# Retiming the per-piece schedule of the SAGE pass: flush points of the cell sums on the tensor engine, and the steps of the auxiliary group's load, selection and matmul

A Trainium2 kernel in raw Bass, reviewed for correctness before it was run.

## The reference

~~~python
import numpy as np
import jax
import jax.numpy as jnp
def _softmax(x, axis=-1):
    return jax.nn.softmax(x, axis=axis)
def _gelu(x):
    return jax.nn.gelu(x, approximate=True)
def _silu(x):
    return jax.nn.silu(x)
def _sigmoid(x):
    return jax.nn.sigmoid(x)
def _layernorm(x, axis=-1, eps=1e-05):
    m = jnp.mean(x, axis=axis, keepdims=True)
    v = jnp.var(x, axis=axis, keepdims=True)
    return (x - m) / jnp.sqrt(v + eps)
def _scatter_add(tgt, idx, src, axis=0):
    return tgt.at[idx].add(src)
def _segment_sum(src, seg, n):
    return jax.ops.segment_sum(src, seg, n)
kernel_name = 'mk_gnn_resnorm_d4_gnn_r8_66adf8'
def setup_inputs(seed: int=0):
    np.random.seed(seed)
    _w = jnp.asarray
    def _rec_inputs():
        import jax
        import jax.numpy as jnp
        _gk = jax.random.key(seed)
        x = -0.0005121 + 1.001 * jax.random.normal(jax.random.fold_in(_gk, 1), (6250, 64), jnp.float32)
        _s = jax.random.randint(jax.random.fold_in(_gk, 2), (100000,), 0, 6250, jnp.int32)
        _d = jax.random.randint(jax.random.fold_in(_gk, 3), (100000,), 0, 6250, jnp.int32)
        _loop = jnp.arange(6250, dtype=jnp.int32)
        src = jnp.concatenate([_s, _d, _loop])
        dst = jnp.concatenate([_d, _s, _loop])
        _o = jnp.argsort(dst, stable=True)
        src = src[_o]
        dst = dst[_o]
        edge_attr_16 = 0.000196303 + 1.00016 * jax.random.normal(jax.random.fold_in(_gk, 11), (206250, 16), jnp.float32)
        edge_attr_64 = 4.59472e-05 + 1.00006 * jax.random.normal(jax.random.fold_in(_gk, 12), (206250, 64), jnp.float32)
        edge_weight = jax.random.uniform(jax.random.fold_in(_gk, 14), (206250,), jnp.float32, 0.0, 0.999998)
        return (x, src, dst, edge_attr_16, edge_attr_64, edge_weight)
    x, src, dst, edge_attr_16, edge_attr_64, edge_weight = _rec_inputs()
    def _L0_gnn_setup():
        import jax, jax.numpy as jnp
        import numpy as np
        N, E, D, EA = (6250, 200000, 64, 16)
        def _glorot(key, shape):
            fan_in, fan_out = (shape[0], shape[1])
            lim = (6.0 / (fan_in + fan_out)) ** 0.5
            return jax.random.uniform(key, shape, jnp.float32, -lim, lim)
        def _sage_conv(x, src, dst, ea, Wl, bl, Wr):
            msg = jax.nn.relu(x[src] + ea)
            s = jax.ops.segment_sum(msg, dst, num_segments=N)
            cnt = jax.ops.segment_sum(jnp.ones((msg.shape[0],), msg.dtype), dst, num_segments=N)
            agg = s / jnp.maximum(cnt, 1.0)[:, None]
            return agg @ Wl + bl + x @ Wr
        key = jax.random.key(seed)
        ks = jax.random.split(key, 16)
        inp = {'x': jax.random.normal(ks[0], (N, D), jnp.float32), 'edge_index': jax.random.randint(ks[1], (2, E), 0, N, jnp.int32), 'edge_attr': jax.random.normal(ks[2], (E, EA), jnp.float32), 'emb_ea': jax.random.normal(ks[3], (EA, D), jnp.float32)}
        for i in range(3):
            inp[f'Wl{i}'] = _glorot(ks[4 + 3 * i], (D, D))
            inp[f'bl{i}'] = jnp.zeros((D,), jnp.float32)
            inp[f'Wr{i}'] = _glorot(ks[5 + 3 * i], (D, D))
        return inp
    _L0_gnn_all = _L0_gnn_setup()
    _L0_gnn_in = {k: v for k, v in _L0_gnn_all.items() if k in ('emb_ea', 'Wl0', 'bl0', 'Wr0', 'Wl1', 'bl1', 'Wr1', 'Wl2', 'bl2', 'Wr2')}
    del _L0_gnn_all
    def _L1_gnn_setup():
        import jax, jax.numpy as jnp
        import numpy as np
        N_NODES = 6250
        N_EDGES = 100000
        D = 64
        def _wgin_layer(x, src, dst, edge_weight, W1, W2):
            msg = edge_weight[:, None] * x[src]
            agg = jax.ops.segment_sum(msg, dst, num_segments=x.shape[0])
            h = jax.nn.relu(agg @ W1.T)
            return h @ W2.T
        key = jax.random.key(seed)
        ks = jax.random.split(key, 7)
        x = jax.random.normal(ks[0], (N_NODES, D), dtype=jnp.float32)
        edge_index = jax.random.randint(ks[1], (2, N_EDGES), 0, N_NODES, dtype=jnp.int64)
        edge_weight = jax.random.uniform(ks[2], (N_EDGES,), dtype=jnp.float32)
        scale = 1.0 / np.sqrt(D)
        W1_0 = jax.random.normal(ks[3], (D, D), dtype=jnp.float32) * scale
        W2_0 = jax.random.normal(ks[4], (D, D), dtype=jnp.float32) * scale
        W1_1 = jax.random.normal(ks[5], (D, D), dtype=jnp.float32) * scale
        W2_1 = jax.random.normal(ks[6], (D, D), dtype=jnp.float32) * scale
        return {'x': x, 'edge_index': edge_index, 'edge_weight': edge_weight, 'W1_0': W1_0, 'W2_0': W2_0, 'W1_1': W1_1, 'W2_1': W2_1}
    _L1_gnn_all = _L1_gnn_setup()
    _L1_gnn_in = {k: v for k, v in _L1_gnn_all.items() if k in ('W1_0', 'W2_0', 'W1_1', 'W2_1')}
    del _L1_gnn_all
    def _L2_gnn_setup():
        import jax, jax.numpy as jnp
        import numpy as np
        N_NODES = 12500
        key = jax.random.key(seed)
        k1, k2, k3 = jax.random.split(key, 3)
        E, D = (156250, 64)
        edge_index = jax.random.randint(k1, (2, E), 0, N_NODES, dtype=jnp.int64)
        x = jax.random.normal(k2, (N_NODES, D), dtype=jnp.float32)
        W = jax.random.normal(k3, (E, D), dtype=jnp.float32)
        return {'edge_index': edge_index, 'x': x, 'W': W}
    _L2_gnn_all = _L2_gnn_setup()
    _L2_gnn_in = {k: v for k, v in _L2_gnn_all.items() if k in ()}
    del _L2_gnn_all
    def _L3_gnn_setup():
        import jax, jax.numpy as jnp
        import numpy as np
        H, C = (8, 8)
        NEG_SLOPE = 0.2
        def _leaky_relu(x):
            return jnp.where(x > 0, x, NEG_SLOPE * x)
        def _gat_layer(x, src, dst, W, a_src, a_dst, b):
            N = x.shape[0]
            h = (x @ W.T).reshape(N, H, C)
            alpha_s = jnp.einsum('nhc,hc->nh', h, a_src)
            alpha_d = jnp.einsum('nhc,hc->nh', h, a_dst)
            e = _leaky_relu(alpha_s[src] + alpha_d[dst])
            e_max = jax.ops.segment_max(e, dst, num_segments=N)
            e_exp = jnp.exp(e - e_max[dst])
            denom = jax.ops.segment_sum(e_exp, dst, num_segments=N)
            alpha = e_exp / denom[dst]
            msg = alpha[:, :, None] * h[src]
            out = jax.ops.segment_sum(msg, dst, num_segments=N)
            return out.reshape(N, H * C) + b
        key = jax.random.key(seed)
        ks = jax.random.split(key, 14)
        N, E = (12500, 200000)
        inp = {'x': jax.random.normal(ks[0], (N, 64), dtype=jnp.float32), 'edge_index': jax.random.randint(ks[1], (2, E), 0, N, dtype=jnp.int64)}
        s = 0.1
        for i, tag in enumerate(['1', '2', '3']):
            k0, k1, k2 = (ks[2 + 4 * i], ks[3 + 4 * i], ks[4 + 4 * i])
            inp['W' + tag] = jax.random.normal(k0, (H * C, 64), dtype=jnp.float32) * s
            inp['as' + tag] = jax.random.normal(k1, (H, C), dtype=jnp.float32) * s
            inp['ad' + tag] = jax.random.normal(k2, (H, C), dtype=jnp.float32) * s
            inp['b' + tag] = jnp.zeros((H * C,), dtype=jnp.float32)
        return inp
    _L3_gnn_all = _L3_gnn_setup()
    _L3_gnn_in = {k: v for k, v in _L3_gnn_all.items() if k in ('W1', 'as1', 'ad1', 'b1', 'W2', 'as2', 'ad2', 'b2', 'W3', 'as3', 'ad3', 'b3')}
    del _L3_gnn_all
    return {'x': x, 'src': src, 'dst': dst, 'edge_attr_16': edge_attr_16, 'edge_attr_64': edge_attr_64, 'edge_weight': edge_weight, 'L0_gnn_emb_ea': _L0_gnn_in['emb_ea'], 'L0_gnn_Wl0': _L0_gnn_in['Wl0'], 'L0_gnn_bl0': _L0_gnn_in['bl0'], 'L0_gnn_Wr0': _L0_gnn_in['Wr0'], 'L0_gnn_Wl1': _L0_gnn_in['Wl1'], 'L0_gnn_bl1': _L0_gnn_in['bl1'], 'L0_gnn_Wr1': _L0_gnn_in['Wr1'], 'L0_gnn_Wl2': _L0_gnn_in['Wl2'], 'L0_gnn_bl2': _L0_gnn_in['bl2'], 'L0_gnn_Wr2': _L0_gnn_in['Wr2'], 'L1_gnn_W1_0': _L1_gnn_in['W1_0'], 'L1_gnn_W2_0': _L1_gnn_in['W2_0'], 'L1_gnn_W1_1': _L1_gnn_in['W1_1'], 'L1_gnn_W2_1': _L1_gnn_in['W2_1'], 'L3_gnn_W1': _L3_gnn_in['W1'], 'L3_gnn_as1': _L3_gnn_in['as1'], 'L3_gnn_ad1': _L3_gnn_in['ad1'], 'L3_gnn_b1': _L3_gnn_in['b1'], 'L3_gnn_W2': _L3_gnn_in['W2'], 'L3_gnn_as2': _L3_gnn_in['as2'], 'L3_gnn_ad2': _L3_gnn_in['ad2'], 'L3_gnn_b2': _L3_gnn_in['b2'], 'L3_gnn_W3': _L3_gnn_in['W3'], 'L3_gnn_as3': _L3_gnn_in['as3'], 'L3_gnn_ad3': _L3_gnn_in['ad3'], 'L3_gnn_b3': _L3_gnn_in['b3']}
def reference(x, src, dst, edge_attr_16, edge_attr_64, edge_weight, L0_gnn_emb_ea, L0_gnn_Wl0, L0_gnn_bl0, L0_gnn_Wr0, L0_gnn_Wl1, L0_gnn_bl1, L0_gnn_Wr1, L0_gnn_Wl2, L0_gnn_bl2, L0_gnn_Wr2, L1_gnn_W1_0, L1_gnn_W2_0, L1_gnn_W1_1, L1_gnn_W2_1, L3_gnn_W1, L3_gnn_as1, L3_gnn_ad1, L3_gnn_b1, L3_gnn_W2, L3_gnn_as2, L3_gnn_ad2, L3_gnn_b2, L3_gnn_W3, L3_gnn_as3, L3_gnn_ad3, L3_gnn_b3):
    import jax
    import jax.numpy as jnp
    def _L0_gnn_ref(x, edge_index, edge_attr, emb_ea, Wl0, bl0, Wr0, Wl1, bl1, Wr1, Wl2, bl2, Wr2):
        import jax, jax.numpy as jnp
        import numpy as np
        N, E, D, EA = (6250, 200000, 64, 16)
        def _glorot(key, shape):
            fan_in, fan_out = (shape[0], shape[1])
            lim = (6.0 / (fan_in + fan_out)) ** 0.5
            return jax.random.uniform(key, shape, jnp.float32, -lim, lim)
        def _sage_conv(x, src, dst, ea, Wl, bl, Wr):
            msg = jax.nn.relu(x[src] + ea)
            s = jax.ops.segment_sum(msg, dst, num_segments=N)
            cnt = jax.ops.segment_sum(jnp.ones((msg.shape[0],), msg.dtype), dst, num_segments=N)
            agg = s / jnp.maximum(cnt, 1.0)[:, None]
            return agg @ Wl + bl + x @ Wr
        src, dst = (edge_index[0], edge_index[1])
        ea = edge_attr @ emb_ea
        x = jax.nn.relu(_sage_conv(x, src, dst, ea, Wl0, bl0, Wr0))
        x = jax.nn.relu(_sage_conv(x, src, dst, ea, Wl1, bl1, Wr1))
        x = _sage_conv(x, src, dst, ea, Wl2, bl2, Wr2)
        return x
    def _L1_gnn_ref(x, edge_index, edge_weight, W1_0, W2_0, W1_1, W2_1):
        import jax, jax.numpy as jnp
        import numpy as np
        N_NODES = 6250
        N_EDGES = 100000
        D = 64
        def _wgin_layer(x, src, dst, edge_weight, W1, W2):
            msg = edge_weight[:, None] * x[src]
            agg = jax.ops.segment_sum(msg, dst, num_segments=x.shape[0])
            h = jax.nn.relu(agg @ W1.T)
            return h @ W2.T
        src = edge_index[0]
        dst = edge_index[1]
        x = _wgin_layer(x, src, dst, edge_weight, W1_0, W2_0)
        x = _wgin_layer(x, src, dst, edge_weight, W1_1, W2_1)
        norm = jnp.linalg.norm(x, axis=1, keepdims=True)
        return x / jnp.maximum(norm, 1e-12)
    def _L2_gnn_ref(edge_index, x, W):
        import jax, jax.numpy as jnp
        import numpy as np
        N_NODES = 12500
        target = edge_index[1]
        messages = x[target] * W
        aggr = jax.ops.segment_sum(messages, target, num_segments=x.shape[0])
        return aggr
    def _L3_gnn_ref(x, edge_index, W1, as1, ad1, b1, W2, as2, ad2, b2, W3, as3, ad3, b3):
        import jax, jax.numpy as jnp
        import numpy as np
        H, C = (8, 8)
        NEG_SLOPE = 0.2
        def _leaky_relu(x):
            return jnp.where(x > 0, x, NEG_SLOPE * x)
        def _gat_layer(x, src, dst, W, a_src, a_dst, b):
            N = x.shape[0]
            h = (x @ W.T).reshape(N, H, C)
            alpha_s = jnp.einsum('nhc,hc->nh', h, a_src)
            alpha_d = jnp.einsum('nhc,hc->nh', h, a_dst)
            e = _leaky_relu(alpha_s[src] + alpha_d[dst])
            e_max = jax.ops.segment_max(e, dst, num_segments=N)
            e_exp = jnp.exp(e - e_max[dst])
            denom = jax.ops.segment_sum(e_exp, dst, num_segments=N)
            alpha = e_exp / denom[dst]
            msg = alpha[:, :, None] * h[src]
            out = jax.ops.segment_sum(msg, dst, num_segments=N)
            return out.reshape(N, H * C) + b
        N = x.shape[0]
        loops = jnp.arange(N, dtype=edge_index.dtype)
        src = jnp.concatenate([edge_index[0], loops])
        dst = jnp.concatenate([edge_index[1], loops])
        x = jax.nn.relu(_gat_layer(x, src, dst, W1, as1, ad1, b1))
        x = jax.nn.relu(_gat_layer(x, src, dst, W3, as3, ad3, b3))
        return _gat_layer(x, src, dst, W2, as2, ad2, b2)
    edge_index = jnp.stack([src, dst])
    x = _layernorm(x + _L0_gnn_ref(x, edge_index, edge_attr_16, L0_gnn_emb_ea, L0_gnn_Wl0, L0_gnn_bl0, L0_gnn_Wr0, L0_gnn_Wl1, L0_gnn_bl1, L0_gnn_Wr1, L0_gnn_Wl2, L0_gnn_bl2, L0_gnn_Wr2), axis=-1)
    x = _layernorm(x + _L1_gnn_ref(x, edge_index, edge_weight, L1_gnn_W1_0, L1_gnn_W2_0, L1_gnn_W1_1, L1_gnn_W2_1), axis=-1)
    x = _layernorm(x + _L2_gnn_ref(edge_index, x, edge_attr_64), axis=-1)
    x = _layernorm(x + _L3_gnn_ref(x, edge_index, L3_gnn_W1, L3_gnn_as1, L3_gnn_ad1, L3_gnn_b1, L3_gnn_W2, L3_gnn_as2, L3_gnn_ad2, L3_gnn_b2, L3_gnn_W3, L3_gnn_as3, L3_gnn_ad3, L3_gnn_b3), axis=-1)
    return x
_drawn_inputs = setup_inputs
def setup_inputs(seed=0):
    import zlib
    import numpy as np
    out = dict(_drawn_inputs(seed))
    spreads = {'L0_gnn_bl0': (0.0, 0.443),
     'L0_gnn_bl1': (0.0, 0.323),
     'L0_gnn_bl2': (0.0, 0.281),
     'L3_gnn_b1': (0.0, 0.307),
     'L3_gnn_b2': (0.0, 0.1),
     'L3_gnn_b3': (0.0, 0.1)}
    factors = {'edge_weight': 200.0,
     'L3_gnn_as1': 5.349,
     'L3_gnn_ad1': 200.0,
     'L3_gnn_as2': 200.0,
     'L3_gnn_ad2': 200.0,
     'L3_gnn_as3': 64.0,
     'L3_gnn_ad3': 200.0}
    for name, (base, spread) in spreads.items():
        noise = np.random.default_rng([zlib.crc32(name.encode()), seed]).standard_normal(out[name].shape)
        drawn = base * np.exp(spread * noise) if base else spread * noise
        out[name] = jnp.asarray(drawn.astype(out[name].dtype))
    for name, factor in factors.items():
        out[name] = (out[name] * factor).astype(out[name].dtype)
    return out
~~~

## The kernel before

This version passed the check below.

Parts that the change does not touch are left out, as marked.

~~~python
import itertools
import numpy as np
import concourse.bass as bass
from concourse import mybir
from concourse.alu_op_type import AluOpType as ALU
from contextlib import ExitStack
F32 = mybir.dt.float32
B16 = mybir.dt.bfloat16
I32 = mybir.dt.int32
ACT = mybir.ActivationFunctionType
AX = mybir.AxisListType.X
N, E, D, EA, H, C = 6250, 206250, 64, 16, 8, 8
P = 128
G = 7
GE = G * P
NG = -(-E // GE)
EP = NG * GE
CH = 512
NCH = -(-(N + 64) // CH)
NP = NCH * CH
TC = CH // P
WIN = 32
SUB = P // H
NSUB = WIN // SUB
R = 3
RR = 6
ROW = D + H
BIG = float(2 ** 50)
EPS = 1e-5
SLOPE = 0.2
PARTS = 3
PART = NG // PARTS
TS = NP // P
GB = 4
SL = 112
MW = 120
NBK = 46
PC = 4
NPC = TS // PC
PW = D + 4
UB = 6
LEAD = 2
GR = 12
QUAD = P // WIN
QUADS = [QUAD, G - QUAD]
BLOADS = 16 * (1 + len(QUADS))
AHEAD = 3
SAGE_BLOCKS, SAGE_GROUPS = 33, 3
GC = 13
NGC = TS // GC
assert TS == PC * NPC and TS == GC * NGC and NG == PARTS * PART and 2 * NG <= 512
assert N * 2521 < 1 << 24 and all(n * 2521 >> 17 == n // TS for n in range(N))
assert NG - GB * NBK == NBK + 1 and NG == (GB + SAGE_GROUPS) * SAGE_BLOCKS
assert NBK % UB and SAGE_BLOCKS % UB and RR == UB and RR % R == 0 and RR * (NG // RR) < NG
def ds(start, size):
    return bass.ds(start, size)
# ... lines 57 to 82 left out
def build(nc, A, out):
    ctx = ExitStack()
    with ctx:
        def sb(name, shape, dt=F32):
            return ctx.enter_context(nc.sbuf_tensor(name, shape, dt))
        def sem(name):
            return Sem(ctx.enter_context(nc.semaphore(name)))
        def dram(name, shape):
            return nc.dram_tensor(name, shape, F32, kind="Internal").ap()
# ... lines 92 to 98 left out
        X = sb("X", [P, NP // P, D])
# ... lines 100 to 150 left out
        Y = sb("Y", [P, TS, D])
# ... lines 152 to 156 left out
        U = sb("U", [H, 2, WIN])
        V = sb("V", [H, 2, WIN])
# ... lines 159 to 185 left out
        NBL = len(blocks)
# ... lines 187 to 196 left out
        GT = GB * G
# ... lines 198 to 212 left out
        scores = ctx.enter_context(nc.psum_tensor("scores", [P, 1024], F32))
        scores2 = ctx.enter_context(nc.psum_tensor("scores2", [P, 1024], F32))
        bank = {i: ctx.enter_context(nc.psum_tensor(f"bank{i}", [P, 512], F32)) for i in [4, 5, 6, 7]}
# ... lines 216 to 567 left out
                        settle(ve, nc.vector.memset(shift[:], 0.0))
                    def window(g, k, start):
                        settle(ve, next_window(ve, g))
                        settle(ve, nc.vector.tensor_tensor(base_col[:], first[:, ds(g, 1)], shift[:], ALU.add))
                        settle(ve, nc.vector.tensor_tensor(stcol[:], part[:], base_col[:], ALU.add))
                        settle(ve, nc.vector.tensor_scalar(bufB[0][0:WIN, :], bufA[0][0:WIN, :].bitcast(I32), stcol[0:WIN, :],
                                                           None, ALU.is_equal))
                        nc.vector.tensor_scalar(subcol[:], subnode[:], base_col[:], -BIG, ALU.add, ALU.mult).then_inc(token_vector_scalar.handle, 1)
                        ve.wait_ge(token_scalar_vector.handle, 1)
                        ve.sem_clear(token_scalar_vector.handle)
                        for n in range(NSUB):
                            for h in range(2):
                                part_cols = slice(h * 512, min(GE, (h + 1) * 512))
                                last = nc.vector.tensor_tensor_reduce(
                                    out=far[n][:, part_cols], in0=scores[:, part_cols],
                                    in1=far[n][:, part_cols], scale=1.0, scalar=-3.0e38, op0=ALU.subtract,
                                    op1=ALU.max, accum_out=submax2[:, n, h:h + 1])
                        settle(ve, last)
                        settle(ve, nc.vector.tensor_reduce(submax[:], submax2[:], AX, ALU.max))
                        nc.vector.tensor_tensor(subpick[:], bc(submax[:], [P, NSUB, SUB], 2),
                                                     bc(pick[:], [P, NSUB, SUB], 1), ALU.mult).then_inc(token_vector_tensor.handle, 1)
                        ve.wait_ge(token_tensor_vector.handle, 1)
                        ve.sem_clear(token_tensor_vector.handle)
                        start = nc.s_assert_within(start, 0, N, skip_runtime_bounds_check_because="a window starts at or below the last destination")
                        m = xT[0:H, ds(start, WIN)]
                        a = auxT[0:H, ds(start, WIN)]
                        nc.vector.tensor_copy(adw[:], a)
                        settle(ve, nc.vector.tensor_tensor(U[:, 0, :], m, a, ALU.add))
                        settle(ve, nc.vector.tensor_tensor(m, m, bank[6][0:H, 0:WIN], ALU.max))
                        settle(ve, nc.vector.tensor_tensor(U[:, 1, :], m, a, ALU.add))
                        settle(ve, nc.vector.scalar_tensor_tensor(V[:], U[:], SLOPE, U[:], ALU.mult, ALU.max))
                        nc.vector.tensor_tensor(dif[:], V[:, 0, :], V[:, 1, :], ALU.subtract).then_inc(token_vector_tensor.handle, 1)
                        ve.wait_ge(token_tensor_vector.handle, 1)
                        ve.sem_clear(token_tensor_vector.handle)
                        ed = bank[4][:, 0:G * 2 * H].rearrange("p (j v) -> p j v", v=2 * H)
                        settle(ve, nc.vector.tensor_tensor(z[:], rows[0][:, :, D:ROW], ed[:, :, 0:H], ALU.add))
                        settle(ve, nc.vector.scalar_tensor_tensor(z[:], z[:], SLOPE, z[:], ALU.mult, ALU.max))
                        settle(ve, nc.vector.tensor_tensor(z[:], z[:], ed[:, :, H:2 * H], ALU.subtract))
                        nc.vector.tensor_scalar(z[:], z[:], 0.0, None, ALU.min).then_inc(token_vector_scalar.handle, 1)
                        ve.wait_ge(token_scalar_vector.handle, 1)
                        ve.sem_clear(token_scalar_vector.handle)
                        nc.vector.tensor_tensor(msg[0][:, :, 0:D].rearrange("p j (h c) -> p j h c", c=C),
                                                     rows[0][:, :, 0:D].rearrange("p j (h c) -> p j h c", c=C),
                                                     bc(msg[0][:, :, D:ROW], [P, G, H, C], 3), ALU.mult).then_inc(token_vector_tensor.handle, 1)
                        ve.wait_ge(token_tensor_vector.handle, 1)
                        ve.sem_clear(token_tensor_vector.handle)
                        w = accT[0:ROW, ds(start, WIN)]
                        settle(ve, nc.vector.tensor_tensor(w, w, bank[5][0:ROW, 64:64 + WIN], ALU.mult))
                        settle(ve, nc.vector.tensor_tensor(w, w, bank[5][0:ROW, 0:WIN], ALU.add))
                    def closing(g):
                        nc.vector.memset(base_col[:], 0.0).then_inc(f_done.handle, 1)
                    further(ve, group, window, closing)
        def over_blocks(body, B):
            for b in range(UB):
                body(b, b, 0)
            def rest(fori):
                with fori(1, B // UB) as it:
                    for u in range(UB):
                        body(it * UB + u, u, it)
                for b in range(UB * (B // UB), B):
                    body(b, b % UB, b // UB)
            return rest
        def after(b, u, it, n):
            return b + n, (u + n) % UB, it + (u + n) // UB
        def laps(per, u, it, j, ring):
            k = per * u + j
            return k % ring, it * (per * UB // ring) + k // ring
        def wait(engine, *pairs):
            some = [(s, c) for s, c in pairs if due(c)]
            for s, c in some:
                engine.wait_ge(s.handle, s.at(c))
            if some:
                engine.sem_inc(s_passed.handle, 1)
        def sage_pass(name, table, nodes, B, per, first_pass=False):
            g0, n1 = GB * B, NG - GB * B
            width = D + 1 if first_pass else D
            attr_ring = attr_first if first_pass else attr_later
            AR = len(attr_ring)
            ea_banks = [bank[0]] if first_pass else [bank[0], bank[1]]
            at_plain = [1] if per == 1 else [1, 5, 9]
            flush = [3, 7, 12]
            at_bin = [1, 4, 7, 10]
            at_aux = [0, 3, 6, 8, 11]
            assert len(at_plain) == per and n1 - per * B in (0, 1)
            spare = list(range(per * B, n1))
            pieces = NPC * B
            cellf = [c.rearrange("p (k w) -> p k w", w=PW) for c in cells]
            payf = [c.rearrange("p (k w) -> p k w", w=PW) for c in pays]
            lo16 = [c.bitcast(B16).rearrange("p (k w) -> p k w", w=2 * PW)[0:SL, :, 2 * D + 1:2 * D + 2] for c in pays]
            binf = [c.rearrange("p (j w) -> p j w", w=PW) for c in pay]
            spread, adj_sum = bank[2], bank[4]
            joint = [bank[3]] if first_pass else [bank[3], bank[4]]
            sums = [bank[5]] if first_pass else [bank[5], bank[7]]
            JR, SR = len(joint), len(sums)
            plain_sum = bank[6][0:width, 0:WIN]
            aux_sum = bank[7][D:P, 0:WIN]
            rank_sum = bank[1][:, 0:TS]
            stored = bins[0:NBK * SL * TS, :].rearrange("(b p t) w -> b p (t w)", p=SL, t=TS)
            def acc_of(b, j):
                return (per + 1) * b + j
            def spot(b, u, it, i, n):
                return (*after(b, u, it, (i + n) // NPC), (i + n) % NPC)
            def binned_ahead(b):
                return first_pass and not (isinstance(b, int) and b + LEAD >= B)
            with nc.Block() as block:
                @block.sync
                def _(sp):
                    def plain_loads(b, u, it, j):
                        n = per * b + j
                        s, lap = laps(per, u, it, j, RR)
                        wait(sp, (s_rows[s], 16 * G * lap))
                        sp.dma_start(idx[s][:], A["src"][ds(n + g0, 1), :, :].rearrange("o p j -> (o p) j")
                                     ).then_inc(s_idx[s].handle, 16)
                        a, lap = laps(per, u, it, j, AR)
                        wait(sp, (q["ea_ready"], n - AR + 1))
                        sp.dma_start(attr_ring[a][0:G * EA, :], A["attr16"][ds(n + g0, 1), :, :].rearrange("o k e -> (o k) e")
                                     ).then_inc(s_attr[a].handle, 16)
                    def source_load(b, u):
                        wait(sp, (q["ids_split"], b - 1))
                        sp.dma_start(ids[u % 2][:].rearrange("p (r j) -> p r j", r=GB),
                                     A["src"][ds(GB * b, GB), :, :].rearrange("r p j -> p r j")).then_inc(s_ids[u % 2].handle, 16)
                    def bin_load(b, r):
                        m = GB * b + r
                        wait(sp, (q["bin_ea_ready"], m - GB + 1))
                        sp.dma_start(attr_bin[r][0:G * EA, :], A["attr16"][ds(m, 1), :, :].rearrange("o k e -> (o k) e")
                                     ).then_inc(s_attr_bin[r].handle, 16)
                    def aux_load(b, u, it, j):
                        g = (GB + per) * b + j
                        s, lap = laps(GB + per, u, it, j, R)
                        wait(sp, (q["aux_ready"], g - R + 1))
                        sp.dma_start(attr64[s], A["attr64"][ds(g, 1), :, :].rearrange("o p f -> (o p) f")
                                     ).then_inc(s_attr64[s].handle, 16)
                    def body(b, u, it):
                        ahead = after(b, u, it, LEAD)
                        for i in range(NPC):
                            if first_pass:
                                if binned_ahead(b):
                                    if i == 0:
                                        source_load(*ahead[:2])
                                    if i in at_bin:
                                        bin_load(ahead[0], at_bin.index(i))
                                if i in at_aux:
                                    aux_load(b, u, it, at_aux.index(i))
                            if i in at_plain and not (isinstance(b, int) and b == B - 1):
                                plain_loads(*after(b, u, it, 1), at_plain.index(i))
                    if first_pass:
                        for b in range(LEAD):
                            source_load(b, b)
                            for r in range(GB):
                                bin_load(b, r)
                    for j in range(per):
                        plain_loads(0, 0, 0, j)
                    over_blocks(body, B)(sp.Fori)
                    end = after(B - 1, (B - 1) % UB, (B - 1) // UB, 1)
                    for n in spare:
                        plain_loads(*end, 0)
                    if first_pass:
                        aux_load(*end, 0)
                @block.gpsimd
                def _(po):
                    def scatter(b, u):
                        for r in range(GB):
                            m = GB * b + r
# ... lines 731 to 757 left out
                def _(pe):
# ... lines 759 to 778 left out
                    def add_cells(b, u, i):
# ... lines 780 to 782 left out
                        for c in range(PC):
                            last = nc.tensor.matmul(sums[u % SR][0:width, 0:MW], cellf[k % RR][0:SL, c, 0:width],
                                                    far_hot[k % RR][0:SL, c * MW:(c + 1) * MW],
                                                    start=i == 0 and c == 0, stop=i == NPC - 1 and c == PC - 1)
                        last.then_inc(q["cells_summed"].handle, 1)
                    def spot_before(b, u, it, i):
# ... lines 789 to 809 left out
                    def plain_event(b, u, it, j):
                        plain_ea(b, u, it, j)
                        if not (isinstance(b, int) and b == 0 and j == 0):
                            plain_sums(*plain_before(b, u, it, j))
                    def bin_event(b, u, r):
# ... lines 815 to 819 left out
                        if r == 0:
                            wait(pe, (q["bins_counted"], b + 1), (q["slot_ready"], b))
                            nc.tensor.matmul(rank_sum, earlier16[:], in_bins[:], start=True, stop=True).then_inc(q["ranked"].handle, 1)
                    def aux_event(b, u, it, j):
                        g = (GB + per) * b + j
                        s, lap = laps(GB + per, u, it, j, R)
# ... lines 826 to 831 left out
                    def body(b, u, it):
                        ahead = after(b, u, it, LEAD)
                        for i in range(NPC):
                            qn, k = NPC * b + i, NPC * u + i
                            if not (isinstance(b, int) and qn == pieces - 1):
                                spread_cells(qn + 1, *spot(b, u, it, i, 1))
                            fetch(qn, k, i)
                            if first_pass:
                                if i in at_bin and binned_ahead(b):
                                    bin_event(ahead[0], ahead[1], at_bin.index(i))
                                if i in at_aux:
                                    aux_event(b, u, it, at_aux.index(i))
                            if i in at_plain:
                                plain_event(b, u, it, at_plain.index(i))
                            begun = isinstance(b, int) and b == 0
                            if first_pass and not (begun and i == 0):
                                adjacency(*spot_before(b, u, it, i))
                            if i in flush:
                                n = flush.index(i)
                                for k in range(flush[n - 1] if n else 0, i + 1):
                                    if n == 0 and k == 0 and begun:
                                        continue
                                    if n and k == flush[n - 1]:
                                        continue
                                    add_cells(*spot_before(b, u, it, k))
# ... lines 857 to 868 left out
                    if first_pass:
                        aux_event(*end, 0)
                    plain_sums(*((*end, 0) if spare else plain_before(*end, 0)))
                @block.vector
                def _(ve):
# ... lines 874 to 896 left out
                        n = per * b + j
                        s, lap = laps(per, u, it, j, RR)
                        wait(ve, (q["sum_ready"], n - R + 1))
                        nc.vector.tensor_tensor(sel[s % R][:], bc(iota[:], [P, G, WIN], 1), bc(drel[:, ds(n + g0, 1), :].rearrange("p o j -> p (o j)"), [P, G, WIN], 2),
                                                ALU.is_equal).then_inc(q["sel_ready"].handle, 1)
                        wait(ve, (s_rows[s], 16 * G * (lap + 1)), (q["ea_ready"], n + 1))
                        nc.vector.tensor_tensor(msg[s % R][:, :, 0:D], rows[s][:, :, 0:D],
                                                ea_banks[(per * u + j) % len(ea_banks)][:, 0:G * D].rearrange("p (j d) -> p j d", d=D), ALU.add
                                                ).then_inc(q["rows_free"].handle, 1)
                    def plain_accumulate(b, u, it, j):
                        n = per * b + j
                        s, lap = laps(per, u, it, j, RR)
                        base = ve.value_load(first_i[0:1, ds(n + g0, 1)], min_val=0, max_val=N)
                        w = accT[0:width, ds(base, WIN)]
                        wait(ve, (q["sum_ready"], n + 1), (q["accumulated"], acc_of(b, j)))
                        nc.vector.tensor_tensor(w, w, plain_sum, ALU.add).then_inc(q["accumulated"].handle, 1)
                    def plain_event(b, u, it, j):
                        plain_add(b, u, it, j)
                        if j:
                            plain_accumulate(b, u, it, j - 1)
                        elif not (isinstance(b, int) and b == 0):
                            plain_accumulate(*after(b, u, it, -1), per - 1)
                    LINKS = 6 + 3 + 3
                    def split(b, u):
                        link.offset = LINKS * b
                        wait(ve, (s_ids[u % 2], 16 * (b // 2 + 1) if isinstance(b, int) else 8 * (b - u % 2) + 16), (q["ranked"], b))
                        link(nc.vector.tensor_scalar(quot[:], ids[u % 2][:], 2521, None, ALU.mult))
                        link(nc.vector.tensor_scalar(quot[:], quot[:], 17, None, ALU.logical_shift_right))
                        nc.vector.scalar_tensor_tensor(rem[:, :], quot[:], -float(TS), ids[u % 2][:], ALU.mult, ALU.add).then_inc(q["ids_split"].handle, 1)
                        ve.wait_ge(q["ids_split"].handle, q["ids_split"].at(b + 1))
                        ve.sem_inc(s_passed.handle, 1)
                        nc.vector.tensor_tensor(hot[:], bc(counts[:, 0:TS], [P, GB * G, TS], 1), bc(rem[:, :], [P, GB * G, TS], 2), ALU.is_equal
                                                ).then_inc(q["bins_hot"].handle, 1)
                        link(nc.vector.tensor_scalar(remb[:, :], rem[:, :], blockbase[:, ds(b, 1)], None, ALU.add))
                        wait(ve, (q["pay_ready"], GB * (b - 1)))
                        link(nc.vector.tensor_scalar(meta[u % 2][:, :, 0], quot[:], 1.0, None, ALU.add))
                        link(nc.vector.tensor_tensor(meta[u % 2][:, :, 1].rearrange("p (r j) -> p r j", r=GB), drel[:, ds(GB * b, GB), :],
                                                     bc(off1[:, ds(GB * b, GB)], [P, GB, G], 2), ALU.add))
                        link(nc.vector.tensor_copy(meta[u % 2][:, :, 2].rearrange("p (r j) -> p r j", r=GB), wgt[:, ds(GB * b, GB), :]))
                        nc.vector.memset(meta[u % 2][:, :, 3], 0.0).then_inc(q["meta_ready"].handle, 1)
                        ve.wait_ge(q["bins_hot"].handle, q["bins_hot"].at(b + 1))
                        ve.sem_inc(s_passed.handle, 1)
                        link(nc.vector.tensor_reduce(totals[:], hot[:].rearrange("p j t -> p t j"), AX, ALU.add))
                        nc.vector.tensor_copy(in_bins[:], totals[:]).then_inc(q["bins_counted"].handle, 1)
                        link(nc.vector.tensor_tensor(same, bc(rem[:, :], [P, GT, GT], 1), bc(rem[:, :], [P, GT, GT], 2), ALU.is_equal))
                        link(nc.vector.tensor_tensor(both[:, :, TS:], same, sooner, ALU.mult))
                    def place(b, u):
                        link.offset = LINKS * b
                        wait(ve, (q["ranked"], b + 1), *[(s_binned[r], 16 * G * (b - 1)) for r in range(GB)])
                        link(nc.vector.tensor_tensor(both[:, :, 0:TS], bc(rank_sum, [P, GT, TS], 1), hot[:], ALU.mult))
                        link(nc.vector.tensor_reduce(ranks[:, :], both, AX, ALU.add))
                        nc.vector.scalar_tensor_tensor(slots[u % 2][:], ranks[:, :], float(TS), remb[:, :], ALU.mult, ALU.add
                                                       ).then_inc(q["slot_ready"].handle, 1)
                        link(nc.vector.tensor_tensor(maxrank[:], maxrank[:], ranks[:, :], ALU.max))
                        assert link.close() == LINKS
                    def aux_event(b, u, it, j):
                        g, k = (GB + per) * b + j, (GB + per) * u + j
                        wait(ve, (q["aux_ready"], g - 1))
                        nc.vector.tensor_tensor(aux_sel[k % 2][:], bc(iota[:], [P, G, WIN], 1), bc(drel[:, ds(g, 1), :].rearrange("p o j -> p (o j)"), [P, G, WIN], 2),
                                                ALU.is_equal).then_inc(q["auxsel_ready"].handle, 1)
                    def aux_accumulate(g):
                        base = ve.value_load(first_i[0:1, ds(g, 1)], min_val=0, max_val=N)
                        w = auxT[D:P, ds(base, WIN)]
                        wait(ve, (q["aux_ready"], g + 1), (q["auxacc_done"], g))
                        nc.vector.tensor_tensor(w, w, aux_sum, ALU.add).then_inc(q["auxacc_done"].handle, 1)
                    def body(b, u, it):
                        ahead = after(b, u, it, LEAD)
                        for i in range(NPC):
                            qn, k = NPC * b + i, NPC * u + i
                            s, lap = laps(NPC, u, it, i, RR)
                            if i == flush[0] + 1 and not (isinstance(b, int) and b == 0):
                                add_block(*after(b, u, it, -1)[:2])
                            far_cells(qn, s, lap)
                            if not (isinstance(b, int) and qn == pieces - 1):
                                near_cells(qn + 1, k + 1)
                            if first_pass and binned_ahead(b):
                                if i == 0:
                                    split(*ahead[:2])
                                if i == at_bin[0] + 1:
                                    place(*ahead[:2])
                            if first_pass and i in at_aux:
                                aux_event(b, u, it, at_aux.index(i))
                            if first_pass and i - 1 in at_aux:
                                aux_accumulate((GB + per) * b + at_aux.index(i - 1))
                            if i in at_plain:
                                plain_event(b, u, it, at_plain.index(i))
                            join(qn, k, s)
                            if first_pass:
                                turned_cells(qn, k, s)
                    if first_pass:
                        nc.vector.tensor_tensor(sooner, bc(counts[:, 0:GT], [P, GT, GT], 1), bc(counts[:, 0:GT], [P, GT, GT], 2), ALU.is_lt)
                        for b in range(LEAD):
                            split(b, b)
                            place(b, b)
                    near_cells(0, 0)
                    over_blocks(body, B)(ve.Fori)
                    end = after(B - 1, (B - 1) % UB, (B - 1) // UB, 1)
                    for n in spare:
                        plain_event(*end, 0)
                    if not spare:
                        plain_accumulate(*after(*end, -1), per - 1)
                    add_block(B - 1, (B - 1) % UB)
                    if first_pass:
                        aux_event(*end, 0)
                        aux_accumulate(NG - 1)
                    if spare:
                        plain_accumulate(*end, 0)
                @block.scalar
                def _(ac):
                    def blank(b, u):
                        wait(ac, (s_blank[u % 2], 16 * (b // 2) if isinstance(b, int) else 8 * (b - u % 2)))
                        width8 = TS * PW // 8
                        ac.dma_start(stored[ds(b, 1), :, :].rearrange("o p (c f) -> (o p) c f", c=8),
                                     bc(zeros[0:SL, 0:width8], [SL, 8, width8], 1)).then_inc(s_blank[u % 2].handle, 16)
                    def weigh(qn, k, s):
                        wait(ac, (q["turned_ready"], qn + 1))
                        for c in range(PC):
                            w = turned[k % R][0:SL, c * P:(c + 1) * P]
                            last = nc.scalar.activation(w, w, ACT.Copy, scale=payf[s][0:SL, c, D + 2:D + 3])
                        last.then_inc(q["weighed"].handle, 1)
                    def cells_load(b, u, it, i):
                        qn = NPC * b + i
                        s, lap = laps(NPC, u, it, i, RR)
                        if first_pass and i == 0:
                            wait(ac, *[(s_binned[r], 16 * G * (b + 1)) for r in range(GB)])
                        wait(ac, (q["weighed" if first_pass else "joined"], qn - RR + 1))
                        ac.dma_start(pays[s][0:SL, :], stored[ds(b, 1), :, i * PC * PW:(i + 1) * PC * PW].rearrange("o p f -> (o p) f")
                                     ).then_inc(s_pays[s].handle, 16)
                    def rectify(qn, s):
                        wait(ac, (q["joined"], qn + 1))
                        nc.scalar.activation(cellf[s][0:SL, :, 0:D], cellf[s][0:SL, :, 0:D], ACT.Relu).then_inc(q["cells_ready"].handle, 1)
                    def keep(b, u, it, i):
                        qn = NPC * b + i
                        s, lap = laps(NPC, u, it, i, R)
                        wait(ac, (q["adj_ready"], qn + 1), (s_kept[s], 16 * lap))
                        nc.scalar.activation(adj_out[s], adj_sum[:, 0:PC * MW], ACT.Copy).then_inc(q["adj_out_ready"].handle, 1)
                        wait(ac, (q["adj_out_ready"], qn + 1))
                        ac.dma_start(adj[ds(b, 1), :, i * PC * MW:(i + 1) * PC * MW].rearrange("o p f -> (o p) f"), adj_out[s]).then_inc(s_kept[s].handle, 16)
                    def pack(b, u, r):
                        m = GB * b + r
                        wait(ac, (q["bin_ea_ready"], m + 1), (s_binned[r], 16 * G * b), (q["meta_ready"], b + 1))
                        nc.scalar.activation(binf[r][:, :, 0:D], bank[0][:, 0:G * D].rearrange("p (j d) -> p j d", d=D), ACT.Copy)
                        nc.scalar.activation(binf[r][:, :, D:PW], meta[u % 2][:, r * G:(r + 1) * G, :], ACT.Copy).then_inc(q["pay_ready"].handle, 1)
                    def plain_event(b, u, it, j):
                        n = per * b + j
                        s, lap = laps(per, u, it, j, RR)
                        wait(ac, (q["rows_free"], n + 1))
                        nc.scalar.activation(msg[s % R][:, :, 0:D], msg[s % R][:, :, 0:D], ACT.Relu).then_inc(q["msg_ready"].handle, 1)
                    def body(b, u, it):
                        ahead = after(b, u, it, LEAD)
                        if first_pass and not (isinstance(b, int) and b + LEAD + 1 >= B):
                            blank(b + LEAD + 1, u + LEAD + 1)
                        for i in range(NPC):
                            qn, k = NPC * b + i, NPC * u + i
                            s, lap = laps(NPC, u, it, i, RR)
                            if first_pass and i in at_bin and binned_ahead(b):
                                pack(ahead[0], ahead[1], at_bin.index(i))
                            if i in at_plain:
                                plain_event(b, u, it, at_plain.index(i))
                            rectify(qn, s)
                            if first_pass:
                                weigh(qn, k, s)
                                if i:
                                    keep(b, u, it, i - 1)
                                elif not (isinstance(b, int) and b == 0):
                                    keep(*after(b, u, it, -1), NPC - 1)
                            if not (isinstance(b, int) and qn + RR >= pieces):
                                cells_load(*spot(b, u, it, i, RR))
                    if first_pass:
# ... lines 1066 to 1115 left out
        def gin_pass(name, table, nodes):
# ... lines 1117 to 1120 left out
            with nc.Block() as block:
# ... lines 1122 to 1149 left out
                def _(pe):
# ... lines 1151 to 1157 left out
                    def body(b, u, it):
                        for i in range(NGC):
                            s, lap = laps(NGC, u, it, i, NBL)
                            wait(pe, (s_block[s], 16 * lap + 16), *([(q["accumulated"], 2 * (b - 1))] if i == 0 else []))
                            for c in range(GC):
                                last = nc.tensor.matmul(sums[u % 2][0:D, 0:MW], nodes[:, i * GC + c, :], blocks[s][:, c * MW:(c + 1) * MW],
                                                        start=i == 0 and c == 0, stop=i == NGC - 1 and c == GC - 1)
                            last.then_inc(q["cells_summed"].handle, 1)
                        if not (isinstance(b, int) and b == 0):
                            plain_sums(b - 1, u - 1)
                    over_blocks(body, B)(pe.Fori)
# ... lines 1169 to 1171 left out
                def _(ve):
# ... lines 1173 to 1191 left out
                    def body(b, u, it):
                        plain_add(b, u, it)
                        if not (isinstance(b, int) and b == 0):
                            accumulate(b - 1, (u - 1) % UB)
                            add_block(b - 1, u - 1)
# ... lines 1197 to 1233 left out
        LO = slice(0, D)
# ... lines 1235 to 1249 left out
        LN_LINKS = 5
# ... lines 1251 to 1271 left out
        HI = slice(D, P)
# ... lines 1273 to 1279 left out
        def sage_dense(i):
            last_one = i == 2
            with nc.Block() as block:
# ... lines 1283 to 1312 left out
                def _(pe):
# ... lines 1314 to 1329 left out
                    for c in range(NCH):
# ... lines 1331 to 1333 left out
                        nc.tensor.matmul(flow[c % 2][HI, :], pair[f"s{i}"][:], accT[:, span(c)], start=True, stop=True
                                         ).then_inc(q["prod_ready"].handle, 1)
                        if i == 0 and c + 2 < NCH:
                            count(c + 2)
                    pe.wait_ge(q["act_ready"].handle, q["act_ready"].at(NCH))
# ... lines 1339 to 1639 left out
        def gat_pass(name):
# ... lines 1641 to 1659 left out
            with nc.Block() as block:
# ... lines 1661 to 1794 left out
                def _(ve):
# ... lines 1796 to 1885 left out
                    LINKS = 2 + 5 + 1
                    DELAY = 7
# ... lines 1888 to 1945 left out
def constants():
    p = np.arange(P)
    f = np.float32
    c = {"c_ident": np.eye(P, dtype=f), "c_counts": np.tile(np.arange(P + 1, dtype=f), (P, 1)),
# ... lines 1950 to 1995 left out
def kernel(**inputs):
# ... lines 1997 to 2000 left out
    aps = {k: nc.dram_tensor("in_" + k, v.shape, mybir.dt.from_np(v.dtype), kind="ExternalInput").ap()
           for k, v in arrays.items()}
    out = nc.dram_tensor("out", (N, D), F32, kind="ExternalOutput").ap()
# ... lines 2004 to 2007 left out
~~~

## The change

The change evens out the work inside each 13-piece block of the SAGE pass. A flush point at step 0 lets the tensor engine finish the previous block's cell sum at once, so the vector engine can add that block to `accT` at step 1 and not step 4. The auxiliary groups move to steps 2, 4, 6, 9 and 11. The vector engine builds each selection matrix one step before the tensor engine needs it.

~~~diff
--- before.py
+++ after.py
@@ -644,11 +644,11 @@
             attr_ring = attr_first if first_pass else attr_later
             AR = len(attr_ring)
             ea_banks = [bank[0]] if first_pass else [bank[0], bank[1]]
             at_plain = [1] if per == 1 else [1, 5, 9]
-            flush = [3, 7, 12]
+            flush = [0, 3, 7, 12]
             at_bin = [1, 4, 7, 10]
-            at_aux = [0, 3, 6, 8, 11]
+            at_aux = [2, 4, 6, 9, 11]
             assert len(at_plain) == per and n1 - per * B in (0, 1)
             spare = list(range(per * B, n1))
             pieces = NPC * B
             cellf = [c.rearrange("p (k w) -> p k w", w=PW) for c in cells]
@@ -973,10 +973,10 @@
                                 if i == 0:
                                     split(*ahead[:2])
                                 if i == at_bin[0] + 1:
                                     place(*ahead[:2])
-                            if first_pass and i in at_aux:
-                                aux_event(b, u, it, at_aux.index(i))
+                            if first_pass and i + 1 in at_aux:
+                                aux_event(b, u, it, at_aux.index(i + 1))
                             if first_pass and i - 1 in at_aux:
                                 aux_accumulate((GB + per) * b + at_aux.index(i - 1))
                             if i in at_plain:
                                 plain_event(b, u, it, at_plain.index(i))
~~~

## The check

The check is the build for the chip, then a run in the instruction-level simulator with its race detector on. The run must end, and the outputs must be finite and agree with the reference within bounds. The ways it can end:

A. it passes
B. a data race: two accesses to the same memory (SBUF, PSUM or DRAM) that nothing orders, a PSUM bank conflict among them
C. a semaphore race: a wait that different increments can meet, or an increment or clear that is not ordered with a wait and can change what the wait sees
D. deadlock or hang: instructions wait on each other for ever, whether the build finds the cycle, the simulator stops, or the run times out
E. NaN or inf turns up in an output or on the way
F. wrong values: finite, but they differ from the reference by more than the check allows
G. a read of memory that was never written or still holds another tile's data, or an access out of bounds
H. the build refuses the kernel: no space, an operand or instruction that the hardware rules do not allow, or a check of the builder such as low-precision accumulation
I. the chip stops the program with an error

## The review, before the run

Numbers: NG = 231, NPC = 13, GB = 4. The first pass has B = 46 and per = 1, with one spare plain group. Later passes have B = 33 and per = 3.

**Tensor engine flush.** At i = 0, n = 0 and the range is k = 0 only. This adds piece 12 of the previous block, skipped when `begun`. At i = 3, k = 1..3 adds pieces 0..2, since `k == flush[n - 1]` skips 0. Steps 7 and 12 are as before. Each piece is still added exactly once and in order, so `start` and `stop` still bracket one block. Safe.

**Single sum bank.** In the first pass `sums = [bank[5]]`. The new block's first `add_cells` stays at step 3, and the previous block's `add_block` is now meant for vector step 1. That gives more slack than before.

**Auxiliary path.** The vector engine calls `aux_event` at steps 1, 3, 5, 8, 10, the tensor engine at 2, 4, 6, 9, 11, and `aux_accumulate` runs at 3, 5, 7, 10, 12.
- `aux_sel[k % 2]` has two slots, and `(q["aux_ready"], g - 1)` covers group g-2, whose matmul and accumulate are already behind.
- At vector step 3, selection j=1 precedes accumulation j=0. It needs only groups of the previous block.
- The one `aux_sum` window is freed before the next matmul: accumulated at 3 before tensor step 4, 5 before 6, 7 before 9, 10 before 11, 12 before the next block's 2.
- No entry is 0, so `i + 1 in at_aux` drops no event. The tail group is 5·46 = 230 = NG-1.
- `aux_load` follows the same list, and its ring wait is unchanged.

**The `accumulated` chain on the vector engine.** This deserves the least trust. `acc_of(b, j)` returns `(per + 1) * b + j`, so each block owns per+1 ordered slots: the plain groups take 0..per-1 and `add_block` takes slot per. `plain_accumulate` waits for `(q["accumulated"], acc_of(b, j))`, every earlier slot. The body of `add_block` is not shown, but it updates the same `accT` with windows that can overlap, so it should wait for `acc_of(b, per)`. The tail agrees: `plain_accumulate` of the last block, then `add_block(B - 1, ...)`, then the spare group.

The vector body places `add_block` by `if i == flush[0] + 1`. With `flush[0]` = 3 that was step 4, after step 1's `plain_event`, which performs `plain_accumulate` for the previous block's last plain group. With `flush[0]` = 0 it is step 1, the same step as `at_plain`'s first entry. Inside the step `add_block` stands at the top and `plain_event` near the bottom, so the order is reversed.

First pass, b = 1, i = 1:
- During b = 0, `plain_event` accumulates nothing, because j = 0 and b = 0. `accumulated` is 0.
- `add_block(0)` waits for slot `acc_of(0, 1)` = 1.
- The only instruction that can supply it is `plain_accumulate(0, 0)`, later in the same in-order vector stream.

The vector engine waits for itself. The tensor, scalar and DMA streams then stop on its semaphores. Per = 3 would fail likewise: two increments exist where three are needed.

If the hidden `add_block` had no such wait, its slot would be counted in place of the plain group's. `plain_accumulate(b-1, per-1)` would then no longer be ordered after it on `accT`, and any tensor wait freeing `plain_sum` by that count could pass early. That would be a data race. It is less likely, since the rest of the chain is strict.

Operands, shapes, dtypes, PSUM footprints and arithmetic are untouched, so build refusal, NaN and bounds faults are unlikely.

Chances: A 5%, B 5%, C 3%, D 83%, E 0.5%, F 2%, G 0.5%, H 0.5%, I 0.5%.

Forecast: D

## The result

The version deadlocked.

~~~text
DeadlockException: Deadlock detected!
simulate(): machine quiescent with 5 timeline(s) still parked — deadlock:
  core 0 I-11851: parked on SemWait { wait: SyncWait { sync_type: semaphore, id: 188, ant_name: Some("accumulated"), wait_mode: sem_ge_imm, wait_value: Some(1), wait_reg: None }, receive_overhead_ns: 11 }
  core 0 I-1593: parked on SemWait { wait: SyncWait { sync_type: semaphore, id: 174, ant_name: Some("slot_ready"), wait_mode: sem_ge_imm, wait_value: Some(4), wait_reg: None }, receive_overhead_ns: 8 }
  core 0 I-19319: parked on SemWait { wait: SyncWait { sync_type: semaphore, id: 190, ant_name: Some("rows_free"), wait_mode: sem_ge_imm, wait_value: Some(2), wait_reg: None }, receive_overhead_ns: 4 }
  core 0 I-273: parked on SemWait { wait: SyncWait { sync_type: semaphore, id: 193, ant_name: Some("aux_ready"), wait_mode: sem_ge_imm, wait_value: Some(6), wait_reg: None }, receive_overhead_ns: 0 }
  core 0 I-3877: parked on SemWait { wait: SyncWait { sync_type: semaphore, id: 178, ant_name: Some("near_ready"), wait_mode: sem_ge_imm, wait_value: Some(16), wait_reg: None }, receive_overhead_ns: 12 }
  Core 0: DVE waits for an instruction of its own.
  The program has branches, so an instruction said to be still to come may never run.
  Core 0: DVE is stuck at I-11851 (EventSemaphore, just before kernel.py:895): accumulated (Sem188) is 0 and must be >= 1. DVE I-11852 (TensorTensor, kernel.py:895) would add 1, but comes 2 instructions after this wait, on the same engine; 218 more instructions would add to it.
  Core 0: PE is stuck at I-3877 (EventSemaphore, just before kernel.py:763): near_ready (Sem178) is 15 and must be >= 16. DVE I-11865 (TensorScalarPtr, kernel.py:878) would add 1, but comes 7 instructions after I-11851, where DVE is stuck; 582 more instructions would add to it.
  Core 0: SP is stuck at I-273 (EventSemaphore, just before kernel.py:698): aux_ready (Sem193) is 5 and must be >= 6. PE I-3899 (Matmult, kernel.py:829) would add 1, but comes 18 instructions after I-3877, where PE is stuck; 75 more instructions would add to it.
  Core 0: ACT is stuck at I-19319 (EventSemaphore, just before kernel.py:1044): rows_free (Sem190) is 1 and must be >= 2. DVE I-11873 (TensorTensor, kernel.py:903) would add 1, but comes 12 instructions after I-11851, where DVE is stuck; 105 more instructions would add to it.
  ... the rest is left out
~~~

## The repair

A later version passed the same check. Against the failing version:

~~~diff
--- before.py
+++ after.py
@@ -958,19 +958,19 @@
                         base = ve.value_load(first_i[0:1, ds(g, 1)], min_val=0, max_val=N)
                         w = auxT[D:P, ds(base, WIN)]
                         wait(ve, (q["aux_ready"], g + 1), (q["auxacc_done"], g))
                         nc.vector.tensor_tensor(w, w, aux_sum, ALU.add).then_inc(q["auxacc_done"].handle, 1)
                     def body(b, u, it):
                         ahead = after(b, u, it, LEAD)
                         for i in range(NPC):
                             qn, k = NPC * b + i, NPC * u + i
                             s, lap = laps(NPC, u, it, i, RR)
-                            if i == flush[0] + 1 and not (isinstance(b, int) and b == 0):
+                            if i == flush[0] + 2 and not (isinstance(b, int) and b == 0):
                                 add_block(*after(b, u, it, -1)[:2])
                             far_cells(qn, s, lap)
                             if not (isinstance(b, int) and qn == pieces - 1):
                                 near_cells(qn + 1, k + 1)
                             if first_pass and binned_ahead(b):
                                 if i == 0:
                                     split(*ahead[:2])
                                 if i == at_bin[0] + 1:
                                     place(*ahead[:2])
~~~

## Why

The fault is an order inside the vector engine's own stream. The change altered `flush` from `[3, 7, 12]` to `[0, 3, 7, 12]`. The vector body places the block addition by `if i == flush[0] + 1`, so that call moved from step 4 to step 1. Step 1 is also the first entry of `at_plain`, for both `[1]` and `[1, 5, 9]`.

Code order within vector step 1 of a block after the first is as follows. `add_block` of the previous block stands at the top. Then come `far_cells`, `near_cells` and, lower down, `plain_event`. With `j` = 0, `plain_event` first calls `plain_add` and then `plain_accumulate(*after(b, u, it, -1), per - 1)`, which is the previous block's last plain group.

The counting semaphore asks for the opposite order. `acc_of(b, j)` returns `(per + 1) * b + j`, so the plain groups of a block take slots 0 to per-1 and the block addition takes slot per. In the first pass per = 1.

- Block 0 has one plain event, with b = 0 and j = 0. It accumulates nothing, so `accumulated` stays at 0.
- In block 1, step 1, the addition of block 0 needs `acc_of(0, 1)` = 1.
- The increment that would meet it belongs to `plain_accumulate` of block 0, which stands after the wait in the same stream.

The waiter comes first in code order and the holder later on the same engine, so the wait can never be met.

The report matches: "accumulated (Sem188) is 0 and must be >= 1", with DVE waiting "for an instruction of its own". The tool names I-11852 as an instruction that would add 1. That is the first increment of this semaphore after the wait, on kernel.py:895, just above `plain_add`, so it is most likely the addition's own increment. The one needed is the later `plain_accumulate`.

The other counts place the stop at block 1, step 1:

- `near_ready` is 15. One `near_cells` runs before the loop, 13 run in block 0 and one at step 0 of block 1. The sixteenth stands after `add_block` in step 1.
- `rows_free` is 1. Block 0's `plain_add` raised it, and block 1's stands lower in step 1. The scalar engine waits for 2.
- `aux_ready` is 5, the five groups of block 0. The tensor engine stops before block 1's first auxiliary matmul, and the sync engine waits for 6.
- `slot_ready` must reach 4. The fourth `place` stands at step 2 of block 1.

These four waits follow from the stalled vector engine and are not causes.

The repair is one expression, `flush[0] + 2`. The block addition now stands at the top of step 2, after step 1's `plain_event` has run `plain_accumulate`. The counter then reaches `acc_of(b, per)` before the addition waits for it. This cures the fault and does not hide it: the repair touches no wait, and only the code order changes to agree with the slots.

The new `flush` list, the new `at_aux` list and the `i + 1 in at_aux` selection all stay in the repaired version, which passes. None of them is a fault with the addition at step 2. In this fault the lengthened list matters through its first entry, which `flush[0] + 1` reads.

The body of `add_block` is left out, so its wait is inferred from the report and from `acc_of`. The later passes were never reached. By the same count with per = 3, block 0 yields two increments where three are needed, so they would stall too (not run).

## On a chip

It would hang on the chip as well (not run there): the wait stands before the increments that could meet it, in the same engine's stream, and the Trainium skill's PSUM page describes the VectorE queue as strict FIFO. The Trainium skill's page Debugging Trainium Hangs lists unsatisfiable semaphore waits as a cause of kernel hangs.

## The review in hindsight

The review chose the right letter and the right cause. The deciding step was to follow `flush[0]` to its use outside the tensor engine. It found that `add_block` had moved into the same step as `plain_event` but above it: "Inside the step `add_block` stands at the top and `plain_event` near the bottom, so the order is reversed." It then worked out the required value 1 and the actual value 0 for block 1, step 1; the report shows both values. It stated openly that the wait in `add_block` was inferred, and what would follow without it.

One argument is incomplete. On `aux_sum` it wrote "accumulated at 3 before tensor step 4" without naming a wait that orders the two engines. Step numbers alone do not order them; it takes a semaphore wait by the tensor engine that covers the accumulation, such as one on `auxacc_done`, and the lines that would hold such a wait are left out. The conclusion survived, since the repaired version keeps that schedule and passes.

## What to carry to other kernels

When a list of schedule points gains a new first entry, find every expression that indexes it, such as `flush[0] + 1`, on every engine, and see which step each one now lands in. Where one engine makes ordered updates through a counting semaphore, write its calls in code order for the first two blocks and compare that with the slot numbers. On one engine, two calls that land in the same step run in the order of the lines, and a wait can never be met when every increment that could meet it comes later in that engine's own stream.
